# A change to a kernel

A Trainium2 kernel in raw Bass. Each change is traced through the code before it is run; then its result is given, and at the end why.

## The inputs

From the reference program:

~~~python
kernel_name = 'mk_early_fusion_d1_tok_img512_r4_da2f59'
~~~

The reference program's inputs, by name, type and shape:

~~~text
x: float32 [128, 3, 196, 196]
txt: float32 [128, 128, 128]
L0_tok_W: float32 [128, 588]
L0_tok_b: float32 [128]
L0_tok_token: float32 [1, 128]
L0_tok_pos: float32 [197, 128]
L0_attn_Wk: float32 [128, 32]
L0_attn_bk: float32 [32]
L0_attn_Wq: float32 [128, 32]
L0_attn_bq: float32 [32]
L0_attn_Wv: float32 [128, 128]
L0_attn_bv: float32 [128]
L0_attn_set_weights: float32 [4]
L0_attn_pos_freqs: float32 [8]
L0_attn_Wg: float32 [128, 128]
L0_attn_bg: float32 [128]
L0_attn_pos_weight: float32 [1]
L0_attn_Wo: float32 [128, 128]
L0_attn_bo: float32 [128]
L0_ffn_gate_w: float32 [64, 128]
L0_ffn_w1: float32 [64, 128, 64]
L0_ffn_w3: float32 [64, 128, 64]
L0_ffn_w2: float32 [64, 64, 128]
L0_ffn_sw1: float32 [128, 128]
L0_ffn_sw3: float32 [128, 128]
L0_ffn_sw2: float32 [128, 128]
~~~

## The kernel

This version passes the check below. Parts that the changes do not touch are left out, as marked.

~~~python
from contextlib import ExitStack
import numpy as np
import concourse.bass as bass
from concourse import mybir
F32 = mybir.dt.float32
BF16 = mybir.dt.bfloat16
I32 = mybir.dt.int32
U32 = mybir.dt.uint32
ALU = mybir.AluOpType
ACT = mybir.ActivationFunctionType
AX = mybir.AxisListType
B, C, H, G = 128, 3, 196, 14
P = H // G
D = 128
# ... lines 15 to 19 left out
E, TOPK, CAP, FH = 64, 2, 256, 64
PAIRS = B // 2
TILE = 128
TILES = [(0, TILE), (TILE, NIMG - TILE), (NIMG, NTXT)]
NT = len(TILES)
# ... lines 25 to 32 left out
W_COL, E_COL, P_COL, T_COL = D, D + 2, D + 4, D + 6
ROW = D + 7
SLOTS = E * CAP
TOKENS = B * L
SPARE = 4 * TILE
# ... lines 38 to 49 left out
for _n, _w in (("ident", 128), ("below", 128), ("mask", 2 * L), ("maskn", 2 * L), ("invn", L), ("iota", CAP),
               ("pos", L), ("tok", 2 * NT), ("sel", SETS), ("delta", 1), ("dpos", 1), ("dump", 8)):
# ... lines 52 to 54 left out
def constants():
# ... lines 56 to 65 left out
    q1 = np.arange(TILE, L)[None, :]
    m1 = (p + TILE <= q1) & (p < T1)
# ... lines 68 to 70 left out
    n = np.concatenate([invn[:, 0:L], invn[:, TILE:L], invn[:, NIMG:L]], 1)
# ... lines 72 to 74 left out
    put("iota", np.arange(CAP)[None, :])
# ... lines 76 to 80 left out
    put("dump", TOKENS + p + TILE * (np.arange(8)[None, :] % 4))
    return t
class Pair:
# ... lines 84 to 90 left out
    def runs(self):
        return self.j is not None or 0 <= self.c < PAIRS
# ... lines 93 to 96 left out
    def number(self):
        return self.c if self.j is None else self.twice + self.c
# ... lines 99 to 103 left out
TAIL0 = PAIRS - 4
def steps(eng, body, begin=0):
# ... lines 106 to 113 left out
    for k in range(TAIL0, PAIRS + SKEW):
        body(Pair(None, None, k))
def wait(eng, sem, pair, back=0):
    q = pair.back(back)
    if q.j is not None or 0 <= q.c < PAIRS:
        eng.wait_ge(sem, q.count())
def wait_dma(eng, sems, pair, each, back=0):
    q = pair.back(back)
    if q.j is not None or q.c >= 0:
        eng.wait_ge(sems[q.u], q.uses() * (16 * each))
class Experts:
    def __init__(self, j, m):
        self.j, self.m = j, m
    def number(self):
        return self.j * 4 + self.m
    def next(self):
        return Experts(self.j, self.m + 1)
    @property
    def u(self):
        return self.m % 2
    @property
    def load(self):
        return self.m % 4
    def fixed(self):
        return isinstance(self.j, int)
def expert_pairs(eng, body):
    turns = E // 8
    for m in range(4):
        body(Experts(0, m))
    with eng.Fori(1, turns - 1) as j:
        for m in range(4):
            body(Experts(j, m))
    for m in range(4):
        body(Experts(turns - 1, m))
def wait_expert(eng, sem, pair, back=0, each=1):
    n = pair.number() + (1 - back)
    if not pair.fixed() or n > 0:
        eng.wait_ge(sem, n * each)
def is_first(pair):
    return pair.fixed() and pair.number() == 0
def is_last(pair):
    return pair.fixed() and pair.number() == E // 2 - 1
def program(nc, t, out, slots_d):
    ctx = ExitStack()
    with ctx:
        def sb(name, shape, dt=F32):
            return ctx.enter_context(nc.sbuf_tensor(name, shape, dt))
        def sem(name):
            return ctx.enter_context(nc.semaphore(name))
        def sems(name):
            return [sem(f"{name}{u}") for u in range(2)]
        const = sb("const", [128, CW])
        def cst(name, p=128):
            a, b = CONST[name]
            return const[0:p, a:b]
        ident = cst("ident")
# ... lines 170 to 185 left out
        gate_raw = sb("gate_raw", [E, D])
        gate_t = sb("gate_t", [D, E])
# ... lines 188 to 201 left out
        neg_half = sb("neg_half", [128, 2 * NT])
# ... lines 203 to 206 left out
        h_t = sb("h_t", [D, 2, 2 * TILE])
# ... lines 208 to 242 left out
        lg_t = sb("lg_t", [2 * E, L])
        lg = sb("lg", [128, 2 * NT, E])
        top = sb("top", [128, 2 * NT, 8])
        topi = sb("topi", [128, 2 * NT, 8], U32)
        hot = sb("hot", [128, 2, 2 * NT, E], BF16)
        both = sb("both", [128, 2 * NT + 1, E], BF16)
        cnt = sb("cnt", [128, 2 * NT, E], BF16)
        picked = sb("picked", [128, 2, 2 * NT, E], BF16)
# ... lines 251 to 253 left out
        carry = sb("carry", [128, 2, E])
# ... lines 255 to 273 left out
        def part(*shape):
            n = int(np.prod(shape))
            a = flat_x[:, at[0]:at[0] + n]
            at[0] += n
            names = "abcd"[:len(shape)]
            return a.rearrange(f"p ({' '.join(names)}) -> p {' '.join(names)}", **dict(zip(names, shape)))
        spare = sb("spare", [128, 3])
        rows = part(4, 4, ROW)
        w13 = part(4, 2, 2 * FH)
        w2 = part(4, D)
        xe_t = part(2, 4 * TILE)
        ae = part(2, CAP)
        ge = part(2, CAP)
        ecur = sb("ecur", [128, 2, 4])
        esel = sb("esel", [128, 4])
# ... lines 289 to 309 stand in the diff
        s_late, s_wtok = sem("s_late"), sem("s_wtok")
        s_pre_v, s_pre_a, s_pre_p, s_pre_pe = sem("s_pre_v"), sem("s_pre_a"), sem("s_pre_p"), sem("s_pre_pe")
        s_setup = sem("s_setup")
        s_xin, s_txt, s_store, s_scat = sems("s_xin"), sems("s_txt"), sems("s_store"), sems("s_scat")
        s_spread = [sems(f"s_spread{n}") for n in range(COPIES)]
        names = """pe_tok pe_th pe_tx pe_k pe_q pe_v pe_g pe_sc pe_pf pe_pa pe_ta1 pe_ta pe_tx2 pe_f1 pe_lgt pe_f3 pe_lg pe_wo pe_o
            v_ht v_bnt v_st1 v_mm1 v_dd1 v_vs1 v_ve1 v_nb1 v_qn v_v v_ma v_mb v_w v_u v_tot v_hb v_hbo v_h2 v_st2 v_mm2 v_dd2
            v_vs2 v_ve2 v_nb2 v_su v_max v_lohi v_imax v_idx v_hot v_both v_cnt v_pick v_place v_over v_slot v_fin
            v_rlo v_sgl v_sg v_ssum v_sinv v_meta
# ... lines 319 to 325 stand in the diff
        e_add = sem("e_add")
        block = ctx.enter_context(nc.Block())
        N_W = 6
        N_SMALL = 4
        N_LATE = 8 + 4 + 6 + 3
        colr = lambda n: t[n].rearrange("(h o) -> h o", o=1)
        row = lambda n, w: t[n].rearrange("(o h) -> o h", o=1).to_broadcast([128, w])
        @block.sync
        def _(sp):
            sp.dma_start(w_raw[:, :, :], t["L0_tok_W"].rearrange("h (a b) -> h a b", b=P)).then_inc(s_wload, 16)
            sp.dma_start(const[:, :], t["consts"]).then_inc(s_const, 16)
            sp.dma_start(pos_raw[:, 0, :], t["L0_tok_pos"][0:TILE, :]).then_inc(s_wload, 16)
            sp.dma_start(pos_raw[0:T1, 1, :], t["L0_tok_pos"][TILE:NIMG, :]).then_inc(s_wload, 16)
            sp.dma_start(tok_col[:, :], t["L0_tok_token"].rearrange("o h -> h o")).then_inc(s_wload, 16)
            sp.dma_start(b_col[:, :], t["L0_tok_b"].rearrange("(h o) -> h o", o=1)).then_inc(s_wload, 16)
# ... lines 341 to 354 left out
            def empty_slots(part):
                sp.wait_ge(s_pre_p, 3)
                init_v = slots_d.rearrange("(n i p) r -> n p i r", p=128, i=8)
                for n in range(part * SLOTS // (128 * 8 * 2), (part + 1) * SLOTS // (128 * 8 * 2)):
                    sp.dma_start(init_v[n], init_rows[:, :, :]).then_inc(s_init, 16)
                if part == 1:
                    sp.dma_start(out[TOKENS:TOKENS + SPARE, :].rearrange("(i p) d -> p i d", p=128), init_rows[:, 0:4, 0:D])\
                        .then_inc(s_init, 16)
            def load(q):
                n = q.number()
                for i in range(2):
                    one = t["x"][bass.ds(n * 2 + i, 1)] if q.j is not None else t["x"][2 * q.c + i:2 * q.c + i + 1]
                    for c in range(C):
                        src = one[:, c].rearrange("o (g r) w -> r (o g) w", r=P)
                        dst = raw[i * CP + c * P:i * CP + (c + 1) * P, q.u, :].rearrange("r (g w) -> r g w", w=H)
                        sp.dma_start(dst, src).then_inc(s_xin[q.u], 16)
            def text(q):
# ... lines 372 to 374 left out
                n = q.number()
                txt = t["txt"][bass.ds(n * 2, 2)] if q.j is not None else t["txt"][2 * q.c:2 * q.c + 2]
# ... lines 377 to 383 left out
            def store(q):
                sp.wait_ge(S["v_fin"], q.count())
                n = q.number()
                o = out[bass.ds(n * (2 * L), 2 * L), :] if q.j is not None else out[q.c * 2 * L:(q.c + 1) * 2 * L, :]
                o = o.rearrange("(s l) d -> l s d", s=2)
                f = fin[:, q.u, :, :].rearrange("p (s t) d -> p t s d", s=2)
                for i, (t0, nt) in enumerate(TILES):
                    sp.dma_start(o[t0:t0 + nt], f[0:nt, i]).then_inc(s_store[q.u], 16)
            def body(k):
                if k.back(-1).runs():
                    text(k.back(-1))
                if k.back(-3).runs():
# ... lines 396 to 398 left out
                    load(k.back(-3))
                if k.back(3).runs():
                    store(k.back(3))
                if k.back(-2).runs():
                    wait(sp, S["pe_tok"], k.back(-2), 2)
                    spread(k.back(-2), 0)
                    spread(k.back(-2), 2)
                    spread(k.back(-2), 1)
                if first(k.back(-2)):
                    late_loads()
                for part in range(2):
# ... lines 410 to 431 stand in the diff
            g = nc.gpsimd
            g.memset(neg_half[:, :], -0.5)
            g.memset(freq[:, :], 0.0).then_inc(s_pre_p, 1)
            g.memset(init_rows[:, :, 0:E_COL], 0.0).then_inc(s_pre_p, 1)
            g.memset(init_rows[:, :, E_COL:P_COL], -1.0)
            g.memset(init_rows[:, :, P_COL:T_COL], 0.0)
            pool.wait_ge(s_const, 16)
            g.tensor_copy(init_rows[:, :, T_COL], cst("dump")).then_inc(s_pre_p, 1)
            pool.wait_ge(s_pre_p, 3)
            def rstd(ve, rs, q, s_ve, s_rs):
                wait(pool, s_ve, q)
                g.tensor_tensor(out=rs[:, q.u], in0=ve[:, q.u], in1=neg_half[:, :], op=ALU.pow).then_inc(s_rs, 1)
            def scatter(q, s):
                for i, (t0, nt) in enumerate(TILES):
                    for r in range(TOPK):
                        g.indirect_dma_start(
                            out=slots_d, out_offset=bass.IndirectOffsetOnAxis(
                                ap=slot[0:nt, q.u, r, s * NT + i:s * NT + i + 1], axis=0),
                            in_=xs[0:nt, q.u, s * NT + i, :], in_offset=None, bounds_check=SLOTS - 1,
                            oob_is_err=False).then_inc(s_scat[q.u], 16)
            def body(k):
# ... lines 453 to 456 left out
                if k.back(3).runs():
                    wait(pool, S["v_slot"], k, 3)
                    wait(pool, S["v_meta"], k, 3)
                    if first(k.back(3)):
                        pool.wait_ge(s_init, 16 * (SLOTS // 1024 + 1))
                    wait(pool, S["p_go"], k, 4)
                    g.tensor_tensor(out=spare[:, 2:3], in0=neg_half[:, 0:1], in1=neg_half[:, 1:2], op=ALU.add)\
                        .then_inc(S["p_go"], 1)
                    for s in range(2):
                        scatter(k.back(3), s)
            steps(pool, body)
            for u in range(2):
# ... lines 469 to 485 stand in the diff
        def _(act):
            a = nc.scalar
            def turn_columns(q, n):
                b0, nb = CHUNKS[n]
                wait_dma(act, s_xin, q, 2 * C)
                wait_dma(act, s_spread[n], q, 2, 1)
                a.activation(cols[:, b0:b0 + nb, :],
                             raw[:, q.u, :].rearrange("p (t b) -> p b t", b=P)[:, b0:b0 + nb, :], ACT.Copy)\
                    .then_inc(S[f"a_d{n}"], 1)
            act.wait_ge(s_pre_p, 1)
            for i in range(2):
                act.dma_start(freq[i * 32:i * 32 + PLANES, :], colr("L0_attn_pos_freqs")).then_inc(s_small, 16)
# ... lines 498 to 516 left out
            def normal_2(z):
                act.wait_ge(S["v_nb2"], z.count())
                wait_dma(act, s_scat, z, 4 * NT, 2)
# ... lines 520 to 549 left out
            def logit_rows(z):
                act.wait_ge(S["pe_lg"], z.count())
                wait(act, S["v_imax"], z, 1)
                a.activation(lg[:, :, :].rearrange("p (s t) e -> p t s e", s=2),
                             bank[:, 5, 0:2 * NT * E].rearrange("p (t s e) -> p t s e", s=2, e=E), ACT.Copy).then_inc(S["a_lg"], 1)
# ... lines 555 to 561 left out
            def distance(k):
# ... lines 563 to 565 left out
                a.activation(ph_a[:, :, :], ph_t[:, :, :], ACT.Abs, bias=cst("delta")).then_inc(S["a_abs"], 1)
# ... lines 567 to 615 left out
            def expert(q):
                wait_expert(act, X["e_tr"], q)
                wait_expert(act, X["e_z"], q, 2)
                a.activation(xe_t[:, q.u, :], bank[:, q.u, :], ACT.Copy).then_inc(X["e_xt"], 1)
                wait_expert(act, X["e_z"], q)
                wait_expert(act, X["e_g"], q, 2)
                a.activation(ae[:, q.u, :], bank[:, 2 + q.u, 0:CAP], ACT.Silu).then_inc(X["e_silu"], 1)
            expert_pairs(act, expert)
        @block.tensor
        def _(pe):
            mm = nc.tensor.matmul
# ... lines 627 to 632 left out
            tr(bank[:, 4, 0:TILE], pos_raw[:, 0, :], ident)
            tr(bank[:, 4, TILE:NIMG], pos_raw[0:T1, 1, :], ident[0:T1, 0:T1])
            tr(bank[:, 5, 0:E], gate_raw[:, :], ident[0:E, 0:E]).then_inc(s_pre_pe, 1)
            def position_products():
                pe.wait_ge(s_pre_a, 3)
                mm(bank[:, 2, 0:L], feat[:, 0:TILE], feat[:, :], start=True, stop=True)
                mm(bank[:, 3, 0:L - TILE], feat[:, TILE:2 * TILE], feat[:, TILE:L], start=True, stop=False,
                   skip_group_check=True)
                mm(bank[:, 3, L - TILE:L], feat[:, NIMG:L], feat[:, NIMG:L], start=False, stop=True,
                   skip_group_check=True).then_inc(s_pre_pe, 1)
                pe.wait_ge(s_setup, 1)
            def token(k):
# ... lines 645 to 649 left out
                for m in range(SHIFT):
                    r = slice(0, KROWS if m + (COPIES - 1) * SHIFT < P else KROWS - CP)
                    ins = mm(bank[:, 7, 0:2 * PATCHES], w_tok[r, m, :], xk[r, k.u, :, m, :],
                             start=(m == 0), stop=(m == SHIFT - 1))
                ins.then_inc(S["pe_tok"], 1)
            def gates(y):
# ... lines 656 to 658 left out
                for s in range(2):
                    ins = mm(bank[:, 5 + s, 0:L], wg[:, :], x_t[:, s, :], start=True, stop=True)
                ins.then_inc(S["pe_g"], 1)
            def token_rows(k):
                pe.wait_ge(S["v_ht"], k.count())
                for s in range(2):
                    for i in range(2):
                        ins = tr(bank[:, 7, (2 * s + i) * D:(2 * s + i + 1) * D], h_t[:, s, i * TILE:(i + 1) * TILE], ident)
                ins.then_inc(S["pe_th"], 1)
            def shared_out(w):
# ... lines 669 to 671 left out
                for s in range(2):
                    for i, (t0, _) in enumerate(TILES):
                        ins = mm(bank[:, 1 + s, i * D:(i + 1) * D], su[:, s, t0:t0 + TILE], sw2[:, :], start=True, stop=True)
                ins.then_inc(S["pe_o"], 1)
            def scores(y):
# ... lines 677 to 681 left out
                for i, (t0, _) in enumerate(TILES):
                    for s in range(2):
                        r = slice(64 * s, 64 * s + 64)
                        b = 6 - 2 * s
                        dst = (bank[:, b, 0:L], bank[:, b + 1, 0:L - TILE], bank[:, b + 1, L - TILE:L])[i]
                        ins = mm(dst, kq[r, y.u, 0, t0:t0 + TILE], qn[r, y.u, t0:L], start=(i < 2), stop=(i != 1),
                                 skip_group_check=True)
                ins.then_inc(S["pe_sc"], 1)
            def counts(w):
# ... lines 691 to 694 left out
                mm(bank[:, 0, 0:n * E], below[:, :], flat, start=True, stop=False)
                for i in range(2 * NT):
                    nt = TILES[i % NT][1]
                    src = both[0:nt, i:i + 1, :].to_broadcast([nt, n - 1 - i, E])
                    ins = mm(bank[:, 0, (i + 1) * E:n * E], ones[0:nt, :], src, start=False, stop=(i == 2 * NT - 1))
                ins.then_inc(S["pe_pf"], 1)
            def position_out(y):
# ... lines 702 to 704 left out
                for s in range(2):
                    for i, (t0, nt) in enumerate(TILES):
                        c0 = (0, L, L + L - TILE)[i]
                        ins = mm(bank[:, 2 + s, t0:L], v[0:nt, y.u, s, i, :], pos_a[0:nt, c0:c0 + L - t0],
                                 start=(i == 0), stop=(i == NT - 1))
                ins.then_inc(S["pe_pa"], 1)
            def phase_out(y, s):
                for i, (t0, nt) in enumerate(TILES):
                    c0 = (0, L, L + L - TILE)[i]
                    ins = mm(bank[:, s, t0:L], v[0:nt, y.u, s, i, :],
# ... lines 715 to 725 left out
            def transpose_2(z):
                pe.wait_ge(S["a_x2"], z.count())
                wait(pe, S["v_mb"], z, -1)
                for s in range(2):
                    for i, (t0, nt) in enumerate(TILES):
                        ins = tr(bank[:, 4 + s, t0:t0 + nt], xs[0:nt, z.u, s * NT + i, 0:D], ident[0:nt, 0:nt])
                ins.then_inc(S["pe_tx2"], 1)
            def shared_1(z):
                pe.wait_ge(S["a_x2t"], z.count())
                for s in (1, 0):
                    ins = mm(bank[:, 4 + s, 0:L], sw1[:, :], x2_t[:, s, :], start=True, stop=True)
                ins.then_inc(S["pe_f1"], 1)
            def logits(z):
                wait(pe, S["v_ma"], z, -1)
                for s in range(2):
                    ins = mm(bank[E * s:E * s + E, 7, 0:L], gate_t[:, :], x2_t[:, s, :], start=True, stop=True)
                ins.then_inc(S["pe_lgt"], 1)
            def shared_3a(z):
                wait(pe, S["v_ma"], z, -1)
                mm(bank[:, 6, 0:L], sw3[:, :], x2_t[:, 0, :], start=True, stop=True)
            def transpose_1(k):
                pe.wait_ge(S["a_xh"], k.count())
                wait(pe, S["v_u"], k, 1)
                for s in range(2):
                    for i, (t0, nt) in enumerate(TILES):
                        ins = tr(bank[:, s, t0:t0 + nt], xh[0:nt, s * NT + i, :], ident[0:nt, 0:nt])
                ins.then_inc(S["pe_tx"], 1)
            def shared_3b(z):
                pe.wait_ge(S["a_lgt"], z.count())
                mm(bank[:, 7, 0:L], sw3[:, :], x2_t[:, 1, :], start=True, stop=True).then_inc(S["pe_f3"], 1)
            def logit_rows(z):
                pe.wait_ge(S["a_lgt"], z.count())
                pe.wait_ge(S["a_sl"], z.count())
                for i, (t0, _) in enumerate(TILES):
                    ins = tr(bank[:, 5, i * TILE:(i + 1) * TILE], lg_t[:, t0:t0 + TILE], ident)
                ins.then_inc(S["pe_lg"], 1)
            def project(y):
                pe.wait_ge(S["v_tot"], y.count())
                for s in range(2):
                    for i, (t0, _) in enumerate(TILES):
                        ins = mm(bank[:, 2 + s, i * D:(i + 1) * D], tot[:, s, t0:t0 + TILE], wo[:, :], start=True, stop=True)
                ins.then_inc(S["pe_wo"], 1)
            def values(k):
                pe.wait_ge(S["a_xt"], k.count())
                for s in range(2):
                    for i, (t0, _) in enumerate(TILES):
                        ins = mm(bank[:, s, i * D:(i + 1) * D], x_t[:, s, t0:t0 + TILE], wv[:, :], start=True, stop=True)
                ins.then_inc(S["pe_v"], 1)
            def keys(k):
                wait(pe, S["a_lg"], k, 2)
                for s in range(2):
                    ins = mm(bank[64 * s:64 * s + 64, 5, 0:L], wk[:, :], x_t[:, s, :], start=True, stop=True)
                ins.then_inc(S["pe_k"], 1)
            def queries(k):
                wait(pe, S["v_su"], k, 2)
                for s in range(2):
                    ins = mm(bank[64 * s:64 * s + 64, 6, 0:L], wq[:, :], x_t[:, s, :], start=True, stop=True)
# ... lines 783 to 822 left out
            def turn(q):
                pe.wait_ge(e_load[q.load], (q.j + (q.m // 4 + 1)) * 64)
                wait_expert(pe, X["e_xt"], q, 2)
                for i in range(4):
                    ins = tr(bank[:, q.u, i * TILE:(i + 1) * TILE], rows[:, q.load, i, 0:D], ident)
                ins.then_inc(X["e_tr"], 1)
            def hidden(q):
                wait_expert(pe, X["e_xt"], q)
                wait_expert(pe, X["e_g"], q, 2)
                for i in range(2):
                    for e in range(2):
                        ins = mm(bank[64 * e:64 * e + 64, 2 + q.u, i * CAP:(i + 1) * CAP],
                                 w13[:, q.load, i, e * FH:(e + 1) * FH], xe_t[:, q.u, e * CAP:(e + 1) * CAP],
                                 start=True, stop=True)
                ins.then_inc(X["e_z"], 1)
# ... lines 838 to 844 stand in the diff
                        ins = mm(bank[:, 4 + 2 * e + q.u, i * D:(i + 1) * D], ge[r, q.u, i * TILE:(i + 1) * TILE],
                                 w2[r, q.load, :], start=True, stop=True)
                ins.then_inc(X["e_y0"], 1)
            def combine(q, back):
# ... lines 849 to 858 stand in the diff
                    turn(q)
                    hidden(q)
                if not is_last(q):
                    turn(q.next())
                if not is_first(q):
                    combine(q, 1)
                result(q)
                if not is_last(q):
                    hidden(q.next())
                else:
                    combine(q, 0)
            expert_pairs(pe, expert)
        @block.vector
        def _(dve):
            vv = nc.vector
            TS, TT, STT = vv.tensor_scalar, vv.tensor_tensor, vv.scalar_tensor_tensor
# ... lines 875 to 879 left out
            vv.memset(w_pad[:, SHIFT - 1, (COPIES - 1) * CP:KROWS], 0.0)
            vv.memset(h_t[:, :, NIMG:2 * TILE], 0.0)
            vv.memset(both[:, 2 * NT, :], 0.0)
            vv.memset(carry[:, 1, :], 0.0)
            vv.memset(ones[:, :], 1.0)
            vv.memset(half_pi[:, :], float(np.pi / 2))
            for i in range(4):
                vv.memset(ecur[:, 1, i:i + 1], float(i // 2 - 2))
            link(vv.memset(feat[:, :], 0.0))
            dve.wait_ge(s_wload, 16 * N_W)
            for n in range(COPIES):
                cols = min(SHIFT, P - n * SHIFT)
                ins = vv.tensor_copy(w_pad[:, 0:cols, n * CP:(n + 1) * CP],
# ... lines 893 to 896 left out
            vv.tensor_copy(below[:, :], cst("below"))
            TS(xs[:, 0, :, T_COL], cst("tok"), -4.0 * L, None, ALU.add)
            TS(xs[:, 1, :, T_COL], cst("tok"), -2.0 * L, None, ALU.add)
            l_row = cst("pos", 40)
            link(vv.reduce_max(wcol[:, 0:1], setw[:, :], AX.X))
            TS(setx[:, 0:SETS], setw[:, :], wcol[:, 0:1], None, ALU.subtract).then_inc(s_pre_v, 1)
            dve.wait_ge(s_pre_pe, 1)
            for m in range(SHIFT):
                ins = vv.tensor_copy(w_tok[:, m, :], bank[0:KROWS, m // 4, (m % 4) * D:(m % 4 + 1) * D])
            ins.then_inc(s_wtok, 1)
            link(TS(ph[:, 0, :], l_row, freq[:, :], TWO_PI, ALU.mult, ALU.mult))
            link(TS(ph[:, 1, :], ph[:, 0, :], float(1 / (2 * np.pi)), None, ALU.mult))
            link(TS(ph[:, 2, :], ph[:, 1, :], ROUND, None, ALU.add))
            link(TS(ph[:, 1, :], ph[:, 2, :], -ROUND, None, ALU.add))
            link(STT(ph[:, 2, :], ph[:, 1, :], -TP1, ph[:, 0, :], ALU.mult, ALU.add))
            link(STT(ph[:, 3, :], ph[:, 1, :], -TP2, ph[:, 2, :], ALU.mult, ALU.add))
            link(STT(ph[:, 2, :], ph[:, 1, :], -TP3, ph[:, 3, :], ALU.mult, ALU.add))
            link(TS(ph[:, 0, :], ph[:, 2, :], cst("dpos", 40), None, ALU.subtract))
            link(STT(ph[:, 3, :], ph[:, 0, :], -1.0, ph[:, 0, :], ALU.mult, ALU.max))
            link(TS(ph[:, 2, :], ph[:, 3, :], -1.0, float(np.pi / 2), ALU.mult, ALU.add))
            TS(ph[:, 1, :], ph[:, 2, :], -PI_LOW, PI_LOW, ALU.max, ALU.min).then_inc(s_pre_v, 1)
            dve.wait_ge(s_pre_a, 2)
            link(vv.reciprocal(wcol[:, 3:4], wcol[:, 1:2]))
            link(TS(setx[:, 2 * SETS:3 * SETS], setx[:, SETS:2 * SETS], wcol[:, 3:4], None, ALU.mult))
            link(TT(setx[:, 3 * SETS:4 * SETS], setx[:, 2 * SETS:3 * SETS], cst("sel"), ALU.mult))
            link(vv.reduce_sum(wcol[:, 4:5], setx[:, 3 * SETS:4 * SETS], AX.X))
            TS(wn[:, :], cst("invn"), wcol[:, 4:5], None, ALU.mult)
            link(TS(wcol[:, 5:6], wcol[:, 2:3], 1.0, None, ALU.add))
            link(vv.reciprocal(wcol[:, 6:7], wcol[:, 5:6]))
            dve.wait_ge(s_pre_pe, 2)
            TS(pos_t[:, 1:NIMG], bank[:, 4, 1:NIMG], b_col[:, :], None, ALU.add)
            for s in range(2):
                TS(h_t[:, s, 0:1], bank[:, 4, 0:1], tok_col[:, :], None, ALU.add)
            vv.tensor_copy(gate_t[:, :], bank[:, 5, 0:E])
            dve.wait_ge(s_late, 16 * N_LATE)
            TS(bg_half[:, :], bg_col[:, :], 0.5, None, ALU.mult)
            dve.wait_ge(s_pre_pe, 3)
            link(STT(pos_a[:, 0:L], bank[:, 2, 0:L], wcol[:, 6:7], cst("maskn")[:, 0:L], ALU.mult, ALU.mult))
            link(STT(pos_a[:, L:2 * L], bank[:, 3, 0:L], wcol[:, 6:7], cst("maskn")[:, L:2 * L], ALU.mult, ALU.mult))
            vv.memset(wcol[:, 7:8], 0.0).then_inc(s_setup, 1)
            stats = {"1": (st1, ms1, dm1, m21, dd1, vs1, ve1), "2": (st2, ms2, dm2, m22, dd2, vs2, ve2)}
            def moments(q, n):
# ... lines 939 to 941 left out
                TT(ms[:, q.u], st[:, q.u, :, mean[0]], st[:, q.u, :, mean[1]], ALU.add)
                TT(dm[:, :], st[:, q.u, :, mean[0]], st[:, q.u, :, mean[1]], ALU.subtract)
                TT(m2[:, :], st[:, q.u, :, square[0]], st[:, q.u, :, square[1]], ALU.add).then_inc(S["v_mm" + n], 1)
            def square(q, n):
                st, ms, dm, m2, dd, vs, ve = stats[n]
                wait(dve, S["v_mm" + n], q)
                TT(dd[:, :], dm[:, :], dm[:, :], ALU.mult).then_inc(S["v_dd" + n], 1)
            def total(q, n):
                st, ms, dm, m2, dd, vs, ve = stats[n]
                wait(dve, S["v_dd" + n], q)
                STT(vs[:, :], dd[:, :], D / 4.0, m2[:, :], ALU.mult, ALU.add).then_inc(S["v_vs" + n], 1)
            def scaled(q, n):
                st, ms, dm, m2, dd, vs, ve = stats[n]
                wait(dve, S["v_vs" + n], q)
                TS(ve[:, q.u], vs[:, :], 1.0 / D, LN_EPS, ALU.mult, ALU.add).then_inc(S["v_ve" + n], 1)
            def token_sum(k):
                dve.wait_ge(S["pe_tok"], k.count())
                wait(dve, S["pe_th"], k, 1)
                TT(h_t[:, :, 1:NIMG], bank[:, 7, 0:2 * PATCHES].rearrange("p (s t) -> p s t", s=2),
                   pos_t[:, 1:NIMG].rearrange("p (o t) -> p o t", o=1).to_broadcast([D, 2, PATCHES]), ALU.add)\
                    .then_inc(S["v_ht"], 1)
            def indices(w):
                dve.wait_ge(S["v_imax"], w.count())
                vv.tensor_copy(xs[:, w.u, :, E_COL:E_COL + 2], topi[:, :, 0:2]).then_inc(S["v_idx"], 1)
            def scaled_query(y):
                dve.wait_ge(S["a_sin"], y.count())
                wait(dve, S["pe_sc"], y, 2)
                TT(qn[:, y.u, :], kq[:, y.u, 1, :], wn[:, :], ALU.mult).then_inc(S["v_qn"], 1)
            def one_hot(w):
                dve.wait_ge(S["v_idx"], w.count())
                wait(dve, S["v_pick"], w, 1)
                for r in range(2):
                    ins = TT(hot[:, r, :, :], cst("iota")[:, 0:E].rearrange("p (o e) -> p o e", o=1).to_broadcast([128, 2 * NT, E]),
                             xs[:, w.u, :, E_COL + r:E_COL + r + 1].to_broadcast([128, 2 * NT, E]), ALU.is_equal)
                ins.then_inc(S["v_hot"], 1)
            def either(w):
                dve.wait_ge(S["v_hot"], w.count())
                wait(dve, S["pe_pf"], w, 1)
                TT(both[:, 0:2 * NT, :], hot[:, 0, :, :], hot[:, 1, :, :], ALU.add).then_inc(S["v_both"], 1)
            def image_stats(k):
                dve.wait_ge(S["a_h"], k.count())
                for i in (0, 1, NT, NT + 1):
                    ins = vv.bn_stats(st1[:, k.u, i, :], h[:, k.u, i // NT, i % NT, :])
                ins.then_inc(S["v_st1"], 1)
            def add_shared(w):
                dve.wait_ge(S["pe_o"], w.count())
                wait_dma(dve, s_store, w, NT, 2)
                TT(fin[:, w.u].rearrange("p (s t) d -> p s (t d)", s=2), bank[:, 1:3, 0:NT * D],
                   h2[:, w.u].rearrange("p (s t) d -> p s (t d)", s=2), ALU.add).then_inc(S["v_fin"], 1)
            def mask(y, s, done, used):
                dve.wait_ge(S["pe_sc"], y.count())
                wait(dve, S[used], y, 1)
                TT(a_t[:, s, :, :], bank[:, 6 - 2 * s:8 - 2 * s, 0:L],
                   cst("mask").rearrange("p (a l) -> p a l", a=2), ALU.mult).then_inc(S[done], 1)
            def bias_scale(q, ms, rs, nb, s_rs, s_nb):
                wait(dve, s_rs, q)
                STT(nb[:, q.u, :], ms[:, q.u, :], -0.5, rs[:, q.u, :], ALU.mult, ALU.mult).then_inc(s_nb, 1)
            def running(w):
                dve.wait_ge(S["pe_pf"], w.count())
                prev, now = carry[:, 1 - w.u, :], carry[:, w.u, :]
                TT(cnt[:, :, :], bank[:, 0, 0:2 * NT * E].rearrange("p (t e) -> p t e", e=E),
                   prev.rearrange("p (o e) -> p o e", o=1).to_broadcast([128, 2 * NT, E]), ALU.add)
                TT(now, bank[:, 0, 2 * NT * E:(2 * NT + 1) * E], prev, ALU.add).then_inc(S["v_cnt"], 1)
            def pick(w):
                dve.wait_ge(S["v_cnt"], w.count())
                for r in range(2):
                    ins = TT(picked[:, r, :, :], hot[:, r, :, :], cnt[:, :, :], ALU.mult)
                ins.then_inc(S["v_pick"], 1)
            def places(w):
                dve.wait_ge(S["v_pick"], w.count())
                vv.reduce_sum(xs[:, w.u, :, P_COL:P_COL + 2].rearrange("p t r -> p r t"),
                              picked[:, :, :, :], AX.X).then_inc(S["v_place"], 1)
            def over_full(w):
                dve.wait_ge(S["v_place"], w.count())
                place = xs[:, w.u, :, P_COL:P_COL + 2].rearrange("p t r -> p r t")
                expert = xs[:, w.u, :, E_COL:E_COL + 2].rearrange("p t r -> p r t")
                TS(over[:, :, :], place, CAP - 0.5, FAR, ALU.is_gt, ALU.mult)
                STT(slotf[:, :, :], expert, float(CAP), place, ALU.mult, ALU.add).then_inc(S["v_over"], 1)
            def slots(w):
                dve.wait_ge(S["v_over"], w.count())
                TT(slot[:, w.u, :, :], slotf[:, :, :], over[:, :, :], ALU.add).then_inc(S["v_slot"], 1)
            def text_stats(q):
                wait_dma(dve, s_txt, q, 1)
                for i in (2, NT + 2):
                    ins = vv.bn_stats(st1[:, q.u, i, :], h[:, q.u, i // NT, i % NT, :])
                ins.then_inc(S["v_bnt"], 1)
            def weigh_position(y):
                dve.wait_ge(S["pe_pa"], y.count())
                dve.wait_ge(S["a_g"], y.count())
                STT(gpos[:, :, :], gt[:, :, :], -1.0, bank[:, 2:4, 0:L], ALU.add, ALU.mult).then_inc(S["v_w"], 1)
            def weigh_sets(y):
                dve.wait_ge(S["pe_ta"], y.count())
                STT(gsets[:, :, :], gt[:, :, :], 1.0, bank[:, 0:2, 0:L], ALU.add, ALU.mult).then_inc(S["v_u"], 1)
            def mix(y):
# ... lines 1036 to 1038 left out
                TT(tot[:, :, :], gsets[:, :, :], gpos[:, :, :], ALU.subtract).then_inc(S["v_tot"], 1)
            def residual(k):
                dve.wait_ge(S["a_xh"], k.count())
                wait(dve, S["v_h2"], k, 2)
                TT(hbo[:, k.u], h[:, k.u].rearrange("p s t d -> p (s t) d"), xh[:, :, :], ALU.add).then_inc(S["v_hb"], 1)
            def residual_bias(k):
                dve.wait_ge(S["v_hb"], k.count())
                TT(hbo[:, k.u], hbo[:, k.u], bo_row[:, :].rearrange("p (o d) -> p o d", o=1).to_broadcast([128, 2 * NT, D]),
                   ALU.add).then_inc(S["v_hbo"], 1)
            def shared_product(z):
# ... lines 1049 to 1051 left out
                TT(su[:, :, :], sl[:, :, :], bank[:, 6:8, 0:L], ALU.mult).then_inc(S["v_su"], 1)
            def top_values(z):
                dve.wait_ge(S["a_lg"], z.count())
                wait_dma(dve, s_scat, z, 4 * NT, 2)
                TS(xs[:, z.u, :, T_COL], xs[:, z.u, :, T_COL], 4.0 * L, None, ALU.add)
                for i in range(2 * NT):
                    ins = vv.max(top[:, i, :], lg[:, i, :])
                ins.then_inc(S["v_max"], 1)
            def second_rows(y):
# ... lines 1061 to 1064 left out
                TT(h2[:, y.u].rearrange("p (s t) d -> p s (t d)", s=2), bank[:, 2:4, 0:NT * D],
                   hbo[:, y.u].rearrange("p (s t) d -> p s (t d)", s=2), ALU.add).then_inc(S["v_h2"], 1)
            def low_high(z):
# ... lines 1068 to 1070 left out
                TS(lo[:, :, :], top[:, :, 0:2], -1.0, None, ALU.min)
                TS(hi[:, :, :], top[:, :, 0:2], -1.0, None, ALU.max).then_inc(S["v_lohi"], 1)
            def second_stats(y):
                dve.wait_ge(S["v_h2"], y.count())
                for i in range(2 * NT):
                    ins = vv.bn_stats(st2[:, y.u, i, :], h2[:, y.u, i, :])
                ins.then_inc(S["v_st2"], 1)
            def top_indices(z):
                for i in range(2 * NT):
                    ins = vv.max_index(topi[:, i, :], top[:, i, :], lg[:, i, :])
                ins.then_inc(S["v_imax"], 1)
            def score_reciprocal(z):
                dve.wait_ge(S["a_small"], z.count())
                vv.reciprocal(rlo[:, :, :], lo[:, :, :]).then_inc(S["v_rlo"], 1)
            def score_low(z):
                dve.wait_ge(S["v_rlo"], z.count())
                STT(sgl[:, :, :], rlo[:, :, :], 0.5 / SIG_M1, slo[:, :, :], ALU.mult, ALU.mult).then_inc(S["v_sgl"], 1)
            def score(z):
                dve.wait_ge(S["v_sgl"], z.count())
                STT(sg[:, :, :], thi[:, :, :], 1.0, sgl[:, :, :], ALU.add, ALU.mult).then_inc(S["v_sg"], 1)
            def score_sum(z):
                dve.wait_ge(S["v_sg"], z.count())
                STT(ssum[:, :], sg[:, :, 0], 1e-20, sg[:, :, 1], ALU.add, ALU.add).then_inc(S["v_ssum"], 1)
            def score_inverse(z):
                dve.wait_ge(S["v_ssum"], z.count())
                vv.reciprocal(sinv[:, :], ssum[:, :]).then_inc(S["v_sinv"], 1)
            def gate_weights(z):
                dve.wait_ge(S["v_sinv"], z.count())
                for r in range(2):
                    ins = STT(xs[:, z.u, :, W_COL + r], sg[:, :, r], ROUTE, sinv[:, :], ALU.mult, ALU.mult)
                ins.then_inc(S["v_meta"], 1)
            def value_rows(k):
# ... lines 1103 to 1105 left out
                TT(v[:, k.u], bank[:, 0:2, 0:NT * D].rearrange("p s (t d) -> p s t d", d=D),
                   bv_row[:, :].rearrange("p (a b d) -> p a b d", a=1, b=1).to_broadcast([128, 2, NT, D]), ALU.add)\
                    .then_inc(S["v_v"], 1)
            def body(k):
# ... lines 1110 to 1174 left out
                    top_indices(z)
                if y.runs():
                    moments(y, "2")
                if z.runs():
                    score_reciprocal(z)
                    score_low(z)
                    score(z)
                    score_sum(z)
                    score_inverse(z)
                    gate_weights(z)
                if k.runs():
# ... lines 1186 to 1230 stand in the diff
                TT(ge[:, q.u, :], ae[:, q.u, :], bank[:, 2 + q.u, CAP:2 * CAP], ALU.mult).then_inc(X["e_g"], 1)
            def weighted(q):
                wait_expert(dve, X["e_w"], q)
                wait_expert(dve, X["e_y0"], q)
                wait_expert(dve, e_add, q, 4, 64)
                for i in range(4):
                    TS(ye[:, q.load, i, :], bank[:, 4 + 2 * (i // 2) + q.u, (i % 2) * D:(i % 2 + 1) * D],
# ... lines 1238 to 1248 stand in the diff
                    gated(q)
# ... lines 1250 to 1261 stand in the diff
        'L0_attn_bg', 'L0_attn_pos_weight', 'L0_attn_Wo', 'L0_attn_bo', 'L0_ffn_gate_w', 'L0_ffn_w1', 'L0_ffn_w3',
        'L0_ffn_w2', 'L0_ffn_sw1', 'L0_ffn_sw3', 'L0_ffn_sw2']
def build(nc, arrays):
    t = {n: nc.dram_tensor(f"in_{n}", a.shape, F32, kind="ExternalInput").ap() for n, a in arrays.items()}
    out = nc.dram_tensor("out_rows", (TOKENS + SPARE, D), F32, kind="ExternalOutput").ap()
    slots_d = nc.dram_tensor("slot_rows", (SLOTS, ROW), F32, kind="Internal").ap()
    program(nc, t, out, slots_d)
def kernel(**inputs):
    import concourse.bacc as _bacc
    from concourse.bass_utils import run_bass_kernel_spmd as _run
    nc = _bacc.Bacc("TRN2", target_bir_lowering=False, num_devices=1)
# ... lines 1273 to 1277 left out
~~~

## The check

Each version is built for the chip and then run in the instruction-level simulator with its race detector on. The run must end, and the outputs must be finite and agree with the reference within bounds. A version can fail by a data race, a semaphore race, a deadlock, NaN or inf, wrong values, a read of memory that it has not written, or a refusal by the build. The simulator fills memory that was never written with NaN and refuses most reads of bytes that still belong to an earlier tile.

## Change 1, to the kernel above

~~~diff
--- before.py
+++ after.py
@@ -289,21 +289,21 @@
         ewd = sb("ewd", [128, 4])
         ewm = sb("ewm", [128, 4])
         ew = sb("ew", [128, 2, 4])
-        epd = sb("epd", [128, 2])
-        esum = sb("esum", [128, 2])
-        edif = sb("edif", [128, 2])
-        epm = sb("epm", [128, 2])
-        esame = sb("esame", [128, 2])
-        eplace = sb("eplace", [128, 2])
-        emate = sb("emate", [128, 2])
-        ekept = sb("ekept", [128, 2])
-        edump = sb("edump", [128, 2])
-        emove = sb("emove", [128, 2])
+        epd = sb("epd", [128, 4])
+        esum = sb("esum", [128, 4])
+        edif = sb("edif", [128, 4])
+        epm = sb("epm", [128, 4])
+        esame = sb("esame", [128, 4])
+        eplace = sb("eplace", [128, 4])
+        emate = sb("emate", [128, 4])
+        ekept = sb("ekept", [128, 4])
+        edump = sb("edump", [128, 4])
+        emove = sb("emove", [128, 4])
         etokf = sb("etokf", [128, 2, 4])
         etok = sb("etok", [128, 4, 4], I32)
         ye = part(4, 4, D)
-        mate = part(4, 2, CAP)
-        ysum = part(4, 2, D)
+        ysum = part(4, 4, D)
+        mate = sb("mate", [128, 4, 4, CAP])
         bank = ctx.enter_context(nc.psum_tensor("bank", [128, 8, 512], F32))
         s_const, s_wload, s_init, s_small = sem("s_const"), sem("s_wload"), sem("s_init"), sem("s_small")
         s_zero = sem("s_zero")
@@ -319,7 +319,7 @@
             a_d0 a_d1 a_d2 a_h a_xh a_xt a_thk a_thq a_abs a_sin a_g a_x2 a_x2t a_lgt a_sl a_lg a_small
             p_rs1 p_rs2 p_go""".split()
         S = {n: sem(n) for n in names}
-        enames = """e_tr e_xt e_z e_silu e_g e_y0 e_sel e_wd e_wm e_w e_cur e_spare e_yv e_comb e_sum
+        enames = """e_tr e_xt e_z e_silu e_g e_y0 e_sel e_wd e_wm e_w e_cur e_sparea e_spareb e_ya e_yb e_comb e_sum
             e_rows e_prep e_psum e_same e_pm e_place e_mate e_mt e_kept e_move e_tok""".split()
         X = {n: sem(n) for n in enames}
         e_load = [sem(f"e_load{i}") for i in range(4)]
@@ -410,22 +410,32 @@
                     if first(k.back(part + 1)):
                         empty_slots(part)
             steps(sp, body, -AHEAD)
-            for u in range(2):
-                sp.wait_ge(s_scat[u], 16 * 4 * NT * (PAIRS // 2))
-                sp.wait_ge(s_store[u], 16 * NT * (PAIRS // 2))
             rows_v = slots_d.rearrange("(a q p) r -> a p q r", p=128, q=4)
             w13_v = [t[n].rearrange("(a e) d h -> a d e h", e=2) for n in ("L0_ffn_w1", "L0_ffn_w3")]
             w2_v = t["L0_ffn_w2"].rearrange("(a e) h d -> a (e h) d", e=2)
-            def fetch(q):
+            def weights(q):
                 n, b = q.number(), q.load
                 wait_expert(sp, X["e_y0"], q, 4)
-                wait_expert(sp, X["e_prep"], q, 4)
                 one = lambda v: (v[n:n + 1] if q.fixed() else v[bass.ds(n, 1)])
-                sp.dma_start(rows[:, b, :, :], one(rows_v).rearrange("o p q r -> (o p) q r")).then_inc(e_load[b], 16)
                 for i in range(2):
                     sp.dma_start(w13[:, b, i, :].rearrange("p (e h) -> p e h", e=2),
                                  one(w13_v[i]).rearrange("o d e h -> (o d) e h")).then_inc(e_load[b], 16)
                 sp.dma_start(w2[:, b, :], one(w2_v).rearrange("o k d -> (o k) d")).then_inc(e_load[b], 16)
+            def fetch(q):
+                n, b = q.number(), q.load
+                wait_expert(sp, X["e_tr"], q, 4)
+                wait_expert(sp, X["e_prep"], q, 4)
+                wait_expert(sp, X["e_tok"], q, 4)
+                one = lambda v: (v[n:n + 1] if q.fixed() else v[bass.ds(n, 1)])
+                sp.dma_start(rows[:, b, :, :], one(rows_v).rearrange("o p q r -> (o p) q r")).then_inc(e_load[b], 16)
+                if not (q.fixed() and q.j == 0):
+                    weights(q)
+            sp.wait_ge(S["pe_tok"], PAIRS)
+            for m in range(4):
+                weights(Experts(0, m))
+            for u in range(2):
+                sp.wait_ge(s_scat[u], 16 * 4 * NT * (PAIRS // 2))
+                sp.wait_ge(s_store[u], 16 * NT * (PAIRS // 2))
             expert_pairs(sp, fetch)
         @block.gpsimd
         def _(pool):
@@ -469,17 +479,18 @@
                 pool.wait_ge(s_store[u], 16 * NT * (PAIRS // 2))
             last_row = pool.to_reg(TOKENS + SPARE - 1)
             def add(q):
-                wait_expert(pool, X["e_yv"], q)
-                wait_expert(pool, X["e_spare"], q, 1)
-                wait_expert(pool, e_add, q, 1, 64)
-                g.tensor_tensor(out=spare[:, 0:1], in0=neg_half[:, 0:1], in1=neg_half[:, 1:2], op=ALU.add)\
-                    .then_inc(X["e_spare"], 1)
-                for m in range(4):
-                    src = ysum[:, q.load, m, :] if m < 2 else ye[:, q.load, m, :]
-                    g.indirect_dma_start(
-                        out=out, out_offset=bass.IndirectOffsetOnAxis(ap=etok[:, q.load, m:m + 1], axis=0),
-                        in_=src, in_offset=None, bounds_check=last_row,
-                        compute_op=ALU.add).then_inc(e_add, 16)
+                n = q.number()
+                for e, (ready, passed) in enumerate((("e_ya", "e_sparea"), ("e_yb", "e_spareb"))):
+                    wait_expert(pool, X[ready], q)
+                    wait_expert(pool, X[passed], q, 1)
+                    if not is_first(q):
+                        pool.wait_ge(e_add, n * 64 - 32 * (1 - e))
+                    g.tensor_tensor(out=spare[:, e:e + 1], in0=neg_half[:, 0:1], in1=neg_half[:, 1:2], op=ALU.add)                        .then_inc(X[passed], 1)
+                    for m in (2 * e, 2 * e + 1):
+                        g.indirect_dma_start(
+                            out=out, out_offset=bass.IndirectOffsetOnAxis(ap=etok[:, q.load, m:m + 1], axis=0),
+                            in_=ysum[:, q.load, m, :], in_offset=None, bounds_check=last_row,
+                            compute_op=ALU.add).then_inc(e_add, 16)
             expert_pairs(pool, add)
             pool.wait_ge(e_add, (E // 2) * 64)
         @block.scalar
@@ -838,7 +849,8 @@
             def result(q):
                 wait_expert(pe, X["e_g"], q)
                 wait_expert(pe, X["e_tok"], q, 2)
-                wait_expert(pe, X["e_yv"], q, 2)
+                wait_expert(pe, X["e_ya"], q, 2)
+                wait_expert(pe, X["e_yb"], q, 2)
                 for i in range(2):
                     for e in range(2):
                         r = slice(64 * e, 64 * e + 64)
@@ -849,10 +861,14 @@
                 u, b = (q.m - back) % 2, (q.m - back) % 4
                 wait_expert(pe, X["e_mt"], q, back)
                 wait_expert(pe, X["e_tok"], q, back)
-                for i in range(2):
-                    for m in range(2):
-                        ins = mm(bank[:, 4 + u, CAP + i * D:CAP + (i + 1) * D], mate[:, b, m, i * TILE:(i + 1) * TILE],
-                                 ye[:, b, 2 + m, :], start=(m == 0), stop=(m == 1))
+                wait_expert(pe, X["e_yb"], q, back + 2)
+                wait_expert(pe, X["e_ya"], q, back + 1)
+                last = is_last(q) and back == 0
+                for e, to in ((0, 6 + u), (1, 4 + (1 - u)))[0:1 if last else 2]:
+                    for i in range(2):
+                        for m in (2 * e, 2 * e + 1):
+                            ins = mm(bank[:, to, CAP + i * D:CAP + (i + 1) * D], mate[:, b, m, i * TILE:(i + 1) * TILE],
+                                     ye[:, b, m, :], start=(m == 2 * e), stop=(m == 2 * e + 1))
                 ins.then_inc(X["e_comb"], 1)
             def expert(q):
                 if is_first(q):
@@ -1186,45 +1202,42 @@
                     value_rows(k)
             steps(dve, body, -1)
             def prepare(q):
-                odd = slice(2, 4)
-                col = lambda c, t: rows[:, q.load, t, c]
-                every = slice(0, 4)
+                col = lambda c: rows[:, q.load, :, c]
                 u = q.u
                 dve.wait_ge(e_load[q.load], (q.j + (q.m // 4 + 1)) * 64)
                 wait_expert(dve, X["e_prep"], q, 1)
                 TS(ecur[:, u, :], ecur[:, 1 - u, :], 2.0, None, ALU.add).then_inc(X["e_cur"], 1)
-                TT(ewd[:, :], col(W_COL, every), col(W_COL + 1, every), ALU.subtract).then_inc(X["e_wd"], 1)
-                TT(epd[:, :], col(P_COL + 1, odd), col(P_COL, odd), ALU.subtract)
-                TT(esum[:, :], col(E_COL, odd), col(E_COL + 1, odd), ALU.add).then_inc(X["e_sum"], 1)
+                TT(esum[:, :], col(E_COL), col(E_COL + 1), ALU.add).then_inc(X["e_sum"], 1)
+                TT(ewd[:, :], col(W_COL), col(W_COL + 1), ALU.subtract).then_inc(X["e_wd"], 1)
+                TT(epd[:, :], col(P_COL + 1), col(P_COL), ALU.subtract)
                 wait_expert(dve, X["e_cur"], q)
-                TT(esel[:, :], col(E_COL, every), ecur[:, u, :], ALU.is_equal).then_inc(X["e_sel"], 1)
+                TT(esel[:, :], col(E_COL), ecur[:, u, :], ALU.is_equal).then_inc(X["e_sel"], 1)
                 wait_expert(dve, X["e_sum"], q)
-                STT(edif[:, :], ecur[:, u, odd], -2.0, esum[:, :], ALU.mult, ALU.add).then_inc(X["e_psum"], 1)
+                STT(edif[:, :], ecur[:, u, :], -2.0, esum[:, :], ALU.mult, ALU.add).then_inc(X["e_psum"], 1)
                 wait_expert(dve, X["e_wd"], q)
                 wait_expert(dve, X["e_sel"], q)
+                TT(epm[:, :], esel[:, :], epd[:, :], ALU.mult).then_inc(X["e_pm"], 1)
                 TT(ewm[:, :], esel[:, :], ewd[:, :], ALU.mult).then_inc(X["e_wm"], 1)
-                TT(epm[:, :], esel[:, odd], epd[:, :], ALU.mult).then_inc(X["e_pm"], 1)
                 wait_expert(dve, X["e_psum"], q)
-                TS(esame[:, :], edif[:, :], -1.0, -1000.0, ALU.is_equal, ALU.mult).then_inc(X["e_same"], 1)
+                TS(esame[:, :], edif[:, :], 1.0, -1000.0, ALU.is_equal, ALU.mult).then_inc(X["e_same"], 1)
+                wait_expert(dve, X["e_pm"], q)
+                TT(eplace[:, :], epm[:, :], col(P_COL), ALU.add).then_inc(X["e_place"], 1)
                 wait_expert(dve, X["e_wm"], q)
-                TT(ew[:, u, :], ewm[:, :], col(W_COL + 1, every), ALU.add).then_inc(X["e_w"], 1)
-                wait_expert(dve, X["e_pm"], q)
-                TT(eplace[:, :], epm[:, :], col(P_COL, odd), ALU.add).then_inc(X["e_place"], 1)
-                TT(edump[:, :], cst("dump")[:, odd], col(T_COL, odd), ALU.subtract)
+                TT(ew[:, u, :], ewm[:, :], col(W_COL + 1), ALU.add).then_inc(X["e_w"], 1)
+                TT(edump[:, :], cst("dump")[:, 0:4], col(T_COL), ALU.subtract)
                 wait_expert(dve, X["e_place"], q)
                 wait_expert(dve, X["e_same"], q)
                 STT(emate[:, :], eplace[:, :], 1000.0, esame[:, :], ALU.add, ALU.add).then_inc(X["e_mate"], 1)
-                vv.tensor_copy(etokf[:, u, 0:2], col(T_COL, slice(0, 2)))
                 wait_expert(dve, X["e_mate"], q)
                 TS(ekept[:, :], emate[:, :], CAP - 0.5, None, ALU.is_lt).then_inc(X["e_kept"], 1)
                 wait_expert(dve, X["e_comb"], q, 4)
-                for i in range(2):
+                for i in range(4):
                     ins = TS(mate[:, q.load, i, :], cst("iota"), emate[:, i:i + 1], None, ALU.is_equal)
                 ins.then_inc(X["e_mt"], 1)
                 wait_expert(dve, X["e_kept"], q)
                 TT(emove[:, :], ekept[:, :], edump[:, :], ALU.mult).then_inc(X["e_move"], 1)
                 wait_expert(dve, X["e_move"], q)
-                TT(etokf[:, u, odd], emove[:, :], col(T_COL, odd), ALU.add).then_inc(X["e_prep"], 1)
+                TT(etokf[:, u, :], emove[:, :], col(T_COL), ALU.add).then_inc(X["e_prep"], 1)
             def gated(q):
                 wait_expert(dve, X["e_silu"], q)
                 wait_expert(dve, X["e_y0"], q, 2)
@@ -1238,11 +1251,19 @@
                        ew[:, q.u, i:i + 1], None, ALU.mult)
                 wait_expert(dve, X["e_prep"], q)
                 vv.tensor_copy(etok[:, q.load, :], etokf[:, q.u, :]).then_inc(X["e_tok"], 1)
-            def finish(q, back):
+            def finish_even(q):
+                wait_expert(dve, X["e_tok"], q)
+                if is_first(q):
+                    vv.tensor_copy(ysum[:, q.load, 0:2, :], ye[:, q.load, 0:2, :]).then_inc(X["e_ya"], 1)
+                    return
+                wait_expert(dve, X["e_comb"], q, 1)
+                TT(ysum[:, q.load, 0:2, :], bank[:, 4 + q.u, CAP:CAP + 2 * D].rearrange("p (i d) -> p i d", d=D),
+                   ye[:, q.load, 0:2, :], ALU.add).then_inc(X["e_ya"], 1)
+            def finish_odd(q, back):
                 u, b = (q.m - back) % 2, (q.m - back) % 4
                 wait_expert(dve, X["e_comb"], q, back)
-                TT(ysum[:, b, :, :], bank[:, 4 + u, CAP:CAP + 2 * D].rearrange("p (i d) -> p i d", d=D),
-                   ye[:, b, 0:2, :], ALU.add).then_inc(X["e_yv"], 1)
+                TT(ysum[:, b, 2:4, :], bank[:, 6 + u, CAP:CAP + 2 * D].rearrange("p (i d) -> p i d", d=D),
+                   ye[:, b, 2:4, :], ALU.add).then_inc(X["e_yb"], 1)
             def expert(q):
                 if is_first(q):
                     prepare(q)
@@ -1250,12 +1271,13 @@
                 if not is_last(q):
                     prepare(q.next())
                 if not is_first(q):
-                    finish(q, 1)
+                    finish_odd(q, 1)
                 if not is_last(q):
                     gated(q.next())
                 weighted(q)
+                finish_even(q)
                 if is_last(q):
-                    finish(q, 0)
+                    finish_odd(q, 0)
             expert_pairs(dve, expert)
 _INS = ['x', 'txt', 'L0_tok_W', 'L0_tok_b', 'L0_tok_token', 'L0_tok_pos', 'L0_attn_Wk', 'L0_attn_bk', 'L0_attn_Wq',
         'L0_attn_bq', 'L0_attn_Wv', 'L0_attn_bv', 'L0_attn_set_weights', 'L0_attn_pos_freqs', 'L0_attn_Wg',
~~~

### Trace

1. Hunks in order.
- Ten small tiles grow from 2 to 4 columns. `mate` leaves the `part` region for its own `[128, 4, 4, CAP]` tensor, and `ysum` becomes 4 by 4 by D.
- `e_spare` and `e_yv` become `e_sparea`, `e_spareb`, `e_ya` and `e_yb`.
- The sync queue loads the first four weight sets once `pe_tok` reaches `PAIRS`. The rows still come after the scatter and store waits.
- The Pool `add` is split into an even half (m 0, 1) and an odd half (m 2, 3), both on `e_add`, with a new threshold.
- PE `result` waits on both y semaphores. `combine` writes columns 256 to 511 of banks `6 + u` and `4 + (1 - u)`.
- DVE `prepare` works on four columns and tests +1. `finish` splits into `finish_even` and `finish_odd`.

2. Space. `part` needs 1024 fewer floats (2048 + 1024 become 2048). `mate` adds 4·4·256·4 = 16 KiB per partition outside it. The allocations are mostly left out, so the total cannot be formed. Two more semaphores join the list.

3. Do the early weights overwrite live data? `w13` and `w2` lie in `flat_x`, whose definition is left out. If it is the token operand `xk`, the last reader is `token`, whose final matmul increments `pe_tok`, and `sp.wait_ge(S["pe_tok"], PAIRS)` covers it. That also implies that the spreads had landed. Which buffer lies underneath is not printed, so some doubt stays.

4. Load counts. For j = 0, `weights` gives 48 and the rows give 16, so 64 meets `(q.j + 1) * 64`. For j = 1, `fetch` first waits for `e_tr` of q-4, which itself needed 64. No increment of the next turn can therefore fill the earlier wait. Rows are read by `turn` and `prepare`, covered by `e_tr` and `e_prep`. Weights are covered by `e_y0`. This part is sound.

5. Meaning of `prepare`. `ecur` is 2n for columns 0, 1 and 2n+1 for columns 2, 3. `edif` = sum − 2·cur = partner − cur. Testing for 1 selects rows whose partner is the next expert up. Even rows then merge into the same pair's odd rows, and odd rows merge into the next pair's even rows. Empty slots have sum −2, so `edif` is even and never 1. Expert 63 has no next expert, and expert 0 has no predecessor, which is the `is_first` copy. A partner place of 256 or more gives `ekept` 0 and matches no `iota` value. The values agree.

6. Dump rows. Column i moves to `TOKENS + p + 128*i`. Empty slots of column i carry the same number through `init_rows`, so indices stay unique within one indirect DMA and differ between columns.

7. DVE order inside `prepare`. `epm` reads `epd` after the wait on `e_sel`, which a later instruction increments. `eplace` waits for `e_pm`, `ew` for `e_wm`, and `emate` for both `e_place` and `e_same`. `edump` precedes `e_mate`, which is waited on before `emove`. Each new read has a later completed increment in front of it.

8. PSUM, pair n. `combine(n, 1)` writes bank 6+par(n-1) and bank 4+par(n).
- `e_tok` ≥ n: `weighted(n-1)` has finished reading its banks.
- `e_yb` ≥ n-2: `finish_odd(n-3)` has left bank 6+par(n-1).
- `e_ya` ≥ n-1: `finish_even(n-2)` has left bank 4+par(n).

`finish_odd(n-2)` reads bank 6+par(n), which is a different one. `result(n)` waits for `e_ya` and `e_yb` ≥ n-1, covering both its banks. Groups follow one another, and each opens with start on m = 2e, so no open group loses its bits. The last call writes only bank 6+u, which `finish_odd(q, 0)` reads.

9. Does anything lock? For n = 1, PE needs `e_tok` ≥ 1, `e_mt` ≥ 1 and no more than `e_ya` ≥ 0. DVE has done `weighted(0)` and then `finish_even(0)` without needing `e_comb`. DVE `finish_odd(1, 1)` needs `e_comb` ≥ 1, which PE gives before `result(1)`. For n = 2, `result` needs `e_yb` ≥ 1, and `finish_odd` of pair 0 ran in DVE's turn 1. For the last pair, `e_comb` reaches 32 and `finish_odd(q, 0)` waits for 32. Every wait has an earlier producer.

10. Buffer reuse. `mate[b]` is rewritten after `e_comb` ≥ n-3, so `combine` of pair n-4 has read it. `ye[b]` was read by PE for n-4, and `finish_odd` of n-1 waited for a later `e_comb`. `ysum[b]` and `etok[b]` rest on `wait_expert(dve, e_add, q, 4, 64)`, so the meaning of `e_add` decides them.

11. The `e_add` count. Pair 0: the even half issues two DMAs (32 increments). The odd half has no `e_add` wait, since `is_first`, and issues two more (32). All four can be in flight. Pair 1, e = 0 waits for `1*64 - 32` = 32. Is 32 proof that the even half of pair 0 has landed? Two completed odd DMAs also give 32, as does any mix of engine completions. The Trainium skill's DMA page says the engines finish independently, and that two in-flight DMAs sharing a semaphore let the later one's early completions fill the earlier one's count. The `e_ya` and `e_yb` waits concern only the sources, not the landing of the adds.

12. Does anything else close it? `e_sparea` and `e_spareb` are incremented by a Pool `tensor_tensor` issued before the DMAs, so they show nothing about completion. Pair 0 even and pair 1 even can hold the same token (experts 0 and 2 are not adjacent, so neither row is moved). Both DMAs then accumulate into the same `out` row. The skill's DMA page says nothing holds the bytes between an accumulate's read and write, and asks for the earlier DMA's semaphore. Here that semaphore's wait is ambiguous.

13. Later trips. At pair n, e = 0 is released at 64n-32 with the odd half of n-1 possibly still open. Then e = 1 waits for 64n while odd n-1 (32) and even n (32) can both be counting, so 64n can be met with an odd n-1 add unfinished. The DVE wait (n-3)·64 before reusing `ysum`, `ye` and `etok` has the same mixture, since even n-3 may be counting beside odd n-4. Before the change, one wait for the full total preceded each group of four, so only the full count could satisfy it. The final wait of 32·64 remains exact.

14. Weighing. The pairing algebra, PSUM turns and build operands hold up. Space and the identity of `flat_x` stay unseen. The first fault to be met is the partial threshold on `e_add`, at pair 1's even half: a wait that increments of different in-flight DMAs can satisfy. The dropped accumulate and the `ysum` reuse follow from it. A checker that treats one Pool queue's DMAs as completing in order would let it through, which leaves some chance of passing. The forecast is a semaphore race.

Verdict before the run: it fails with a semaphore race (chance of passing: 27 in 100).

### Result

The version failed with a semaphore race.

~~~text
SemaphoreRace: Pool (I-1238) waits for semaphore $240 e_add >= 32, which can be met by Pool (I-1229) (incremented it to 16), Pool (I-1230) (incremented it to 32) and also by Pool (I-1233) (incremented it to 48), Pool (I-1234) (incremented it to 64): on hardware the wait may pass after either.
~~~

## Trying a fix

Step 11 found it: I-1229 and I-1230 are pair 0's even adds, I-1233 and I-1234 its odd adds, and I-1238 is pair 1's wait for 32. Steps 12 and 13 follow. Each half needs its own semaphore, at the `weighted` and final waits too.

~~~diff
--- before.py
+++ after.py
@@ -324,5 +324,5 @@
         X = {n: sem(n) for n in enames}
         e_load = [sem(f"e_load{i}") for i in range(4)]
-        e_add = sem("e_add")
+        e_add = sems("e_add")
         block = ctx.enter_context(nc.Block())
         N_W = 6
@@ -480,10 +480,8 @@
             last_row = pool.to_reg(TOKENS + SPARE - 1)
             def add(q):
-                n = q.number()
                 for e, (ready, passed) in enumerate((("e_ya", "e_sparea"), ("e_yb", "e_spareb"))):
                     wait_expert(pool, X[ready], q)
                     wait_expert(pool, X[passed], q, 1)
-                    if not is_first(q):
-                        pool.wait_ge(e_add, n * 64 - 32 * (1 - e))
+                    wait_expert(pool, e_add[e], q, 1, 32)
                     g.tensor_tensor(out=spare[:, e:e + 1], in0=neg_half[:, 0:1], in1=neg_half[:, 1:2], op=ALU.add)                        .then_inc(X[passed], 1)
                     for m in (2 * e, 2 * e + 1):
@@ -491,7 +489,8 @@
                             out=out, out_offset=bass.IndirectOffsetOnAxis(ap=etok[:, q.load, m:m + 1], axis=0),
                             in_=ysum[:, q.load, m, :], in_offset=None, bounds_check=last_row,
-                            compute_op=ALU.add).then_inc(e_add, 16)
+                            compute_op=ALU.add).then_inc(e_add[e], 16)
             expert_pairs(pool, add)
-            pool.wait_ge(e_add, (E // 2) * 64)
+            for e in range(2):
+                pool.wait_ge(e_add[e], (E // 2) * 32)
         @block.scalar
         def _(act):
@@ -1246,5 +1245,6 @@
                 wait_expert(dve, X["e_w"], q)
                 wait_expert(dve, X["e_y0"], q)
-                wait_expert(dve, e_add, q, 4, 64)
+                for e in range(2):
+                    wait_expert(dve, e_add[e], q, 4, 32)
                 for i in range(4):
                     TS(ye[:, q.load, i, :], bank[:, 4 + 2 * (i // 2) + q.u, (i % 2) * D:(i % 2 + 1) * D],
~~~

Each half waits for its own 32n, the full count then issued, and DVE's 32(n-3) precedes only increments issued after Pool's wait for that count. Odd n-1 may overlap even n, but adjacent experts' shared tokens are merged and their dump rows differ. Older pairs are covered through the previous half. One more semaphore is needed. A hidden data race or a wrong value in the new pairing remains the main risk; success is more likely. Chance of passing: 83 in 100.

The patched version passed the check.

The run confirms that every `e_add` wait is now unambiguous to the check and that no hidden fault follows in the simulator; no chip ran it. This is a cure: each Pool wait asks for all that its semaphore has been promised so far. Nothing of the change is given up, since odd n-1 may still overlap even n. The `weighted` waits and the final waits were not tested alone.

## Why change 1 failed

The rule comes from the message and from the Trainium skill's DMA page: transfers in flight on one semaphore can fill each other's count. Before the change, one wait for all 64n issued increments preceded each group of four.

A chip could be harmed too (not run): a token with experts 0 and 2 is added in both even halves, and the page says a write landing inside another accumulate is lost.

The trace in hindsight. The forecast of a semaphore race was right. Step 11 decided it, and step 12 supplied the shared `out` row.

Step 13's further mixed waits, 64n before the odd half and (n-3)·64 in `weighted`, follow from the code, but the message names only the first wait, at pair 1's even half. The patched version has neither.

Steps 2 and 3 rested on left-out lines; step 3's `xk` was a guess. The patched version keeps the same allocations, early weight loads, pairing and PSUM turns, so those doubts are settled for the check only, not for a chip.

To carry over. When a group of DMAs on one semaphore is split so that two parts can be in flight together, check each wait's threshold against every increment that can be in flight with the ones it is meant to cover: where another part's increments can help to reach it, it does not say which part has landed.
